# A change to a kernel

A Trainium2 kernel in raw Bass. Each change is traced through the code before it is run; then its result is given, and at the end why.

## The inputs

From the reference program:

~~~python
kernel_name = 'mk_xattn_ffn_d1_seqx_r4_1ac5d1'
~~~

The reference program's inputs, by name, type and shape:

~~~text
x: float32 [8, 256, 512]
ctx_2048: float32 [8, 256, 512]
_lenS2: int32 [8]
L0_xattn_w_q: float32 [512, 512]
L0_xattn_b_q: float32 [512]
L0_xattn_w_k: float32 [512, 512]
L0_xattn_b_k: float32 [512]
L0_xattn_w_v: float32 [512, 512]
L0_xattn_b_v: float32 [512]
L0_xattn_w_k_img: float32 [512, 512]
L0_xattn_b_k_img: float32 [512]
L0_xattn_w_v_img: float32 [512, 512]
L0_xattn_b_v_img: float32 [512]
L0_xattn_w_o: float32 [512, 512]
L0_xattn_b_o: float32 [512]
L0_xattn_g_q: float32 [512]
L0_xattn_g_k: float32 [512]
L0_xattn_g_k_img: float32 [512]
L0_ffn_router_weight: float32 [8, 512]
L0_ffn_router_bias: float32 [8]
L0_ffn_gate_up_proj: float32 [8, 512, 1024]
L0_ffn_gate_up_proj_bias: float32 [8, 1024]
L0_ffn_down_proj: float32 [8, 512, 512]
L0_ffn_down_proj_bias: float32 [8, 512]
~~~

## The kernel

This version passes the check below. Parts that the changes do not touch are left out, as marked.

~~~python
from contextlib import ExitStack
import numpy as np
import concourse.bass as bass
from concourse import mybir
F32 = mybir.dt.float32
F32R = mybir.dt.float32r
BF16 = mybir.dt.bfloat16
U32 = mybir.dt.uint32
I32 = mybir.dt.int32
ALU = mybir.AluOpType
ACT = mybir.ActivationFunctionType
AX = mybir.AxisListType.X
B = 8
S = 256
D = 512
NH = 16
HD = 32
C = 4
NE = 8
T = 2048
LN_EPS = 1e-5
RMS_EPS = 1e-6
SCALE = 1.0 / float(np.sqrt(np.float32(HD)))
ALPHA = 1.702
LIMIT = 7.0
NT = 23
ER = 2048
RW = 520
SKIP = 4096
TR = NE * ER // 128
GW = 2048
DW = 2056
def program(nc, x, ctxT, wqkvo, bias, bd3, rwT, wga, wgb, wd, cst, cm, out):
    qs = [nc.dram_tensor(f"qs{b}", (2, HD, NH * S), F32, kind="Internal").ap() for b in range(B)]
    ks = [nc.dram_tensor(f"ks{b}", (2, HD, NH * S), F32, kind="Internal").ap() for b in range(B)]
    vs = [nc.dram_tensor(f"vs{b}", (128, 2 * D), F32, kind="Internal").ap() for b in range(B)]
    hb = nc.dram_tensor("hb", (T, RW), F32, kind="Internal").ap()
    slot = nc.dram_tensor("slot", ((TR + 1) * 128, 1), F32, kind="Internal").ap()
    with ExitStack() as top:
        queues = {n: [] for n in ("tensor", "vector", "scalar", "gpsimd", "sync")}
        done = {n: top.enter_context(nc.semaphore(f"done_{n}")) for n in ("tensor", "vector", "scalar", "gpsimd")}
# ... lines 42 to 44 left out
        def op(eng, fn, *waits):
            count[eng] += 1
            queues[eng].append((fn, [w for w in waits if w is not None], done[eng], 1))
            return (done[eng], count[eng])
        def pe(fn, *waits):
            return op("tensor", fn, *waits)
        def dve(fn, *waits):
            return op("vector", fn, *waits)
        def act(fn, *waits):
            return op("scalar", fn, *waits)
        def pool(fn, *waits):
            return op("gpsimd", fn, *waits)
        def dma(eng, key, fn, *waits):
            if key not in dsem:
                dsem[key] = top.enter_context(nc.semaphore(f"d_{key}"))
                dcount[key] = 0
            dcount[key] += 16
            queues[eng].append((fn, [w for w in waits if w is not None], dsem[key], 16))
            return (dsem[key], dcount[key])
        def load(key, dst, src, *waits, eng="sync"):
            return dma(eng, key, lambda e: e.dma_start(dst, src), *waits)
        def sb(ctx, name, shape, dt=F32):
            return ctx.enter_context(nc.sbuf_tensor(name, shape, dt))
        bank = [top.enter_context(nc.psum_tensor(f"bank{i}", [128, 512], F32)) for i in range(8)]
# ... lines 69 to 86 left out
        IOTA = cmt[:, 0:32].rearrange("p (t j e) -> p t j e", t=2, j=2)
        IO8 = cmt[:, 0:8]
        EBASE = cmt[:, 32:40]
        RB = cmt[:, 40:56]
        PIDX = cmt[:, 56:57]
        MH = cmt[0:24, 57:58]
        ML = cmt[0:24, 58:59]
        TI8 = cmt[:, 136:136 + 8 * NT].rearrange("p (i e) -> p i e", e=8)
        IT8 = cmt[:, 320:320 + 8 * NT].rearrange("p (i e) -> p i e", e=8)
        TOK = cmt[:, 504:520]
        SPT = cmt[:, 60:61]
        SPR = cmt[:, 61:62]
# ... lines 99 to 102 left out
        def mm3(o, lh, ll, rh, rl):
            def emit(e):
                n = len(lh)
                last = None
                for c in range(n):
                    for j, (a, b) in enumerate(((lh[c], rh[c]), (lh[c], rl[c]), (ll[c], rh[c]))):
                        last = nc.tensor.matmul(o, a, b, start=(c == 0 and j == 0), stop=(c == n - 1 and j == 2))
                return last
            return emit
        def transposes(o, src, n, np_=128, w=128):
            def emit(e):
                for k in range(n):
                    last = nc.tensor.transpose(o[:, k * np_:(k + 1) * np_], src[:, k * w:(k + 1) * w],
                                               ident[0:np_, 0:np_])
                return last
            return emit
        def split_psum(hi, lo, src, ready, *waits):
            th = act(lambda e: e.activation(hi, src, ACT.Copy), ready, *waits)
            tl = dve(lambda e: e.tensor_tensor(lo, src, hi.bitcast(F32), ALU.subtract), th)
            return th, tl
# ... lines 123 to 131 left out
        with ExitStack() as ctx:
            WH = [sb(ctx, f"wh{i}", [128, C * D], F32R) for i in range(3)] + [whi3]
            WL = [sb(ctx, f"wl{i}", [128, C * D], F32R) for i in range(3)] + [wlo3]
# ... lines 135 to 163 left out
            def load_batch(b):
                p = b % 2
                x_in[b] = load(f"x{p}", xt[p][:], x[b * S:(b + 1) * S, :].rearrange("(t p) d -> p t d", p=128), x_free[p])
                c_in[b] = load(f"c{p}", cr[p][:], ctxT[b], *c_free[p])
# ... lines 168 to 170 left out
            def load_w(i, p, *waits):
                return load(f"w{p}", wraw[p][:], wqkvo[i], *waits)
            def split_w(i, p, ready):
                th = act(lambda e: e.activation(WH[i][:], wraw[p][:], ACT.Copy), ready)
                tl = dve(lambda e: e.tensor_tensor(WL[i][:], wraw[p][:], WH[i][:].bitcast(F32), ALU.subtract), th)
                w_t[i] = (th, tl)
                return tl
# ... lines 178 to 187 left out
            def mbank():
                ring["m"] += 1
                return (ring["m"] - 1) % 4
            def tbank():
                ring["t"] += 1
                return 4 + (ring["t"] - 1) % 4
# ... lines 194 to 209 left out
            def ln_transposes(b):
                p = b % 2
                for t in range(2):
                    k = tbank()
                    g = pe(transposes(bank[k], hn[t], 4), ln_t[(b, t)], t_id, *free[k])
                    hn_free[t] = g
                    src = bank[k][:].rearrange("p (c n) -> p c n", c=4)
                    th, tl = split_psum(hth[p][:, :, t * 128:(t + 1) * 128], htl[p][:, :, t * 128:(t + 1) * 128],
                                        src, g, ht_free[p])
                    free[k] = [th, tl]
                ht_t[b] = (th, tl)
            def ctx_split(b):
                p = b % 2
                th = act(lambda e: e.activation(cth[p][:], cr[p][:], ACT.Copy), c_in[b], ct_free[p])
                tl = dve(lambda e: e.tensor_tensor(ctl[p][:], cr[p][:], cth[p][:].bitcast(F32), ALU.subtract), th)
                ct_t[b] = (th, tl)
                c_free[p] = [th, tl]
# ... lines 227 to 235 left out
            def bd_split():
                th = act(lambda e: e.activation(bdh[:], bdr[:], ACT.Copy), t_bd)
                tl = dve(lambda e: e.tensor_tensor(bdl[:], bdr[:], bdh[:].bitcast(F32), ALU.subtract), th)
                tm = dve(lambda e: e.tensor_scalar(bdl[:], bdl[:], ML, None, ALU.mult), tl, t_cm)
                return dve(lambda e: e.scalar_tensor_tensor(out=bds[:], in0=bdh[:].bitcast(F32), scalar=MH, in1=bdl[:],
                                                            op0=ALU.mult, op1=ALU.add), tm)
# ... lines 242 to 273 left out
            def normalise(kind, u, r_):
                return dve(lambda e: e.scalar_tensor_tensor(out=pf[u][:], in0=pf[u][:], scalar=sr[u][:, 0:1],
                                                            in1=bi[3 + kind][:], op0=ALU.mult, op1=ALU.mult), r_)
            def to_heads(b, kind, t, u, n_):
                k = tbank()
                g = pe(transposes(bank[k], pf[u], 4), n_, *free[k])
                pf_free[u] = g
                src = bank[k][:].rearrange("p (c n) -> p c n", c=4)
                th, tl = split_psum(qth[kind][:, :, t * 128:(t + 1) * 128], qtl[kind][:, :, t * 128:(t + 1) * 128],
                                    src, g, qt_free[kind])
                free[k] = [th, tl]
                return th, tl
            def store_heads(b, kind, th, tl):
                dst = (qs if kind == 0 else ks)[b]
                for n, (tile, tok) in enumerate(((qth[kind], th), (qtl[kind], tl))):
                    for h4 in range(4):
                        o = dst[n].rearrange("d (h m) -> d h m", h=4)[:, h4, :]
                        i = tile[32 * h4:32 * h4 + 32, :, :].bitcast(F32).rearrange("p c n -> p (c n)")
                        z = load(f"s{kind}", o, i, tok)
                qt_free[kind] = z
                (q_out if kind == 0 else k_out)[b] = z
            for b in range(B):
# ... lines 296 to 303 left out
                _, _ = project(b, 2, 0)
# ... lines 305 to 326 left out
        with ExitStack() as ctx:
# ... lines 328 to 357 left out
            M = sb(ctx, "M", [128, 2, NE], BF16)
# ... lines 359 to 369 left out
            for i in range(3):
                one_t.append(dve(lambda e, i=i: e.memset(kst[i][96:97, :, :].bitcast(F32), 1.0), *(over_a if i == 0 else ())))
            def load_stacks(b):
                i = b % 3
                w = list(st_free[i])
                for n, (dst, src, tok, part) in enumerate(((qst, qs, q_out, (0, 0, 1)), (kst, ks, k_out, (0, 1, 0)))):
                    for quad, plane in enumerate(part):
                        st_in[b] = load(f"st{i}", dst[i][32 * quad:32 * quad + 32, :, :].bitcast(F32)
                                        .rearrange("p h n -> p (h n)"), src[b][plane], tok[b], *w)
                v_in[b] = load(f"vb{i}", vb[i][:], vs[b], v_out[b], *w)
# ... lines 380 to 383 left out
            def head(b, cb, h4):
                return h4 * 4 + cb
            def score_max(b, n):
                cb, h4 = divmod(n, 4)
                s_ = head(b, cb, h4)
                i = b % 3
                k = n % 2
                def emit(e):
                    for t in range(2):
                        last = nc.tensor.matmul(bank[k][:, t * 256:(t + 1) * 256],
                                                qst[i][0:96, s_, t * 128:(t + 1) * 128], kst[i][0:96, s_, :],
                                                start=True, stop=True)
                    return last
                g = pe(emit, st_in[b], *free[k])
                d_ = dve(lambda e: e.tensor_reduce(mx[b % 2][:, :, n], bank[k][:].rearrange("p (t n) -> p t n", t=2),
                                                   AX, ALU.max), g, *mx_free[b % 2])
                free[k] = [d_]
                mx_t[(b, n // 8)] = d_
            def send_max(b, half_):
                k = 7
                def emit(e):
                    for t in range(2):
                        last = nc.tensor.transpose(bank[k][0:8, t * 128:(t + 1) * 128],
                                                   mx[b % 2][:, t, 8 * half_:8 * half_ + 8], ident[:])
                    return last
                g = pe(emit, mx_t[(b, half_)], *free[k])
                if half_:
                    mx_free[b % 2] = [g]
                a_ = act(lambda e: e.activation(nm[half_][:].rearrange("h t n -> h (t n)"), bank[k][0:8, 0:256],
                                                ACT.Copy, scale=-1.0), g, m_in.get((b - 1, half_)))
                free[k] = [a_]
                row = qst[b % 3][96:97, :, :].bitcast(F32).rearrange("p (h c) n -> p c h n", c=4)
                for j in range(2):
                    m_in[(b, half_)] = load(f"m{half_}", row[:, 2 * half_ + j, :, :],
                                            nm[half_][4 * j:4 * j + 4, :, :].rearrange("h t n -> h (t n)"), a_)
            pt_free = [None] * 6
            pt_t = {}
            pn = [0]
            def probs(b, n):
                cb, h4 = divmod(n, 4)
                s_ = head(b, cb, h4)
                i = b % 3
                k = 2 + n % 2
                u = pn[0] % 6
                pn[0] += 1
                def emit(e):
                    for t in range(2):
                        last = nc.tensor.matmul(bank[k][:, t * 256:(t + 1) * 256],
                                                kst[i][0:97, s_, t * 128:(t + 1) * 128], qst[i][0:97, s_, :],
                                                start=True, stop=True)
                    return last
                g = pe(emit, st_in[b], m_in[(b, n // 8)], one_t[2], *free[k])
                a_ = act(lambda e: e.activation(pt[u][:], bank[k][:], ACT.Exp, scale=SCALE), g, pt_free[u])
                free[k] = [a_]
                pt_t[(b, n)] = (u, a_)
                return g
            o_t = {}
# ... lines 441 to 443 left out
            def values(b, g4):
# ... lines 445 to 448 left out
                def emit(e):
                    for half_ in range(2):
                        for t in range(2):
                            for j in range(4):
                                lhs = onef[:] if half_ else vb[b % 3][:, t * D + g4 * 128 + 32 * j:t * D + g4 * 128 + 32 * j + 32]
                                last = nc.tensor.matmul(bank[k][32 * j:32 * j + 32, half_ * 256:half_ * 256 + 256], lhs,
                                                        pt[us[j][0]][:, t * 256:(t + 1) * 256],
                                                        start=(t == 0), stop=(t == 1))
                    return last
# ... lines 458 to 462 left out
                free[k] = [m_]
                h_ = act(lambda e: e.activation(oh_[b % 2][:, g4, :], of[f][:], ACT.Copy), m_, o_free[b % 2])
                l_ = pool(lambda e: e.tensor_tensor(ol_[0][:, g4, :], of[f][:], oh_[b % 2][:, g4, :].bitcast(F32),
                                                    ALU.subtract), h_, o_free[(b + 1) % 2])
                of_free[f] = l_
                o_t[b] = (h_, l_)
                return g
            xb_free = [None, None]
# ... lines 471 to 477 left out
            def load_x(b):
                for t in range(2):
                    xb_in[(b, t)] = load(f"xb{t}", xb[t][:], x[b * S + t * 128:b * S + (t + 1) * 128, :], xb_free[t],
                                         *(over_a if b == 0 else ()))
            def out_project(b, t):
                k = 6 + t
# ... lines 484 to 490 left out
                p_ = pool(lambda e: e.tensor_tensor(xb[t][:], xb[t][:], bo[:], ALU.add), xb_in[(b, t)], b_in)
                a_ = dve(lambda e: e.tensor_tensor(xb[t][:], bank[k][:], xb[t][:], ALU.add), g, p_)
                free[k] = [a_]
                s_ = dve(lambda e: e.bn_stats(st6B[:], xb[t][:]), a_)
                s_ = dve(lambda e: e.bn_aggr(mvB[:], st6B[:]), s_)
                v_ = dve(lambda e: e.tensor_scalar(veB[:], mvB[:, 1:2], LN_EPS, None, ALU.add), s_)
                r_ = pool(lambda e: e.tensor_tensor(rsB[:], veB[:], half[:, 0:1], ALU.pow), v_, nm_free[0])
                n_ = dve(lambda e: e.tensor_scalar(nmB[:], mvB[:, 0:1], rsB[:, 0:1], -1.0, ALU.mult, ALU.mult), r_, nm_free[0])
                h_ = act(lambda e: e.activation(hr[t][:, 0:512], xb[t][:], ACT.Identity, scale=rsB[:, 0:1],
                                                bias=nmB[:, 0:1]), n_, hr_free[t])
                nm_free[0] = h_
                x2_t[(b, t)] = a_
                h2_t[(b, t)] = h_
            h2t_free = [None]
            def router_turn(b, t):
                k = 7
                g = pe(transposes(bank[k], hr[t], 4), h2_t[(b, t)], *free[k])
                a_ = act(lambda e: e.activation(h2t[:], bank[k][:], ACT.Copy), g, h2t_free[0])
                free[k] = [a_]
                h2t_t[0] = a_
            h2t_t = [None]
            def router(b, t):
                k = 6
                def emit(e):
                    for c in range(C):
                        last = nc.tensor.matmul(bank[k][:, t * 8:t * 8 + 8], h2t[:, c * 128:(c + 1) * 128],
                                                rw[:, c * NE:(c + 1) * NE], start=(c == 0), stop=(c == C - 1))
                    return last
                g = pe(emit, h2t_t[0], t_rw, *free[k])
                h2t_free[0] = g
                free[k] = [g]
                lg_t[(b, t)] = g
# ... lines 523 to 525 left out
            def choose(b):
# ... lines 527 to 530 left out
                for t in range(2):
                    m_ = dve(lambda e, t=t: e.max(m8[:, t, :], lg[:, t, :]), c_)
                d_ = dve(lambda e: e.tensor_tensor(dd[:], m8[:, :, 1], m8[:, :, 0], ALU.subtract), m_)
                e_ = act(lambda e: e.activation(ee[:], dd[:], ACT.Exp), d_)
                for t in range(2):
                    i_ = dve(lambda e, t=t: e.max_index(ix[:, t, :], m8[:, t, :], lg[:, t, :]), m_)
# ... lines 537 to 539 left out
                M_ = dve(lambda e: e.tensor_tensor(M[:], oht[:, :, 0, :], oht[:, :, 1, :], ALU.add), o_, rk[0])
                s_ = dve(lambda e: e.tensor_scalar(se[:], ee[:], 1.0, None, ALU.add), e_)
                w_ = dve(lambda e: e.reciprocal(wa[:], se[:]), s_)
                w2_ = dve(lambda e: e.tensor_tensor(wb[:], ee[:], wa[:], ALU.mult), w_)
                for t in range(2):
                    a_ = dve(lambda e, t=t: e.tensor_scalar(tmp8[:, t, :], oht[:, t, 0, :], wa[:, t:t + 1], None, ALU.mult), w_)
                for t in range(2):
                    y_ = dve(lambda e, t=t: e.scalar_tensor_tensor(out=hr[t][:, 512:520], in0=oht[:, t, 1, :],
                                                                   scalar=wb[:, t:t + 1], in1=tmp8[:, t, :],
                                                                   op0=ALU.mult, op1=ALU.add), a_, w2_, *([hr_free[t]]))
                for t in range(2):
                    z_ = dve(lambda e, t=t: e.tensor_copy(sc3[:, t, 0, :].bitcast(F32R), hr[t][:, 512:520]), y_, s3_free[0])
                for t in range(2):
                    z1 = dve(lambda e, t=t: e.tensor_copy(sc3[:, t, 1, :], sc3[:, t, 0, :]), z_)
                    z2 = dve(lambda e, t=t: e.tensor_tensor(sc3[:, t, 2, :], hr[t][:, 512:520], sc3[:, t, 0, :], ALU.subtract), z_)
                return M_, y_, z2
            s3_free = [None]
            s3t_free = [None]
            def rank(b, M_, y_, z2):
                k = 7
                def emit(e):
                    r = bank[k]
                    nc.tensor.matmul(r[:, 0:8], tri[:], M[:, 0, :], start=True, stop=True)
                    nc.tensor.matmul(r[:, 8:16], tri[:], M[:, 1, :], start=True, stop=False)
                    nc.tensor.matmul(r[:, 8:16], ones[:], M[:, 0, :], start=False, stop=True)
                    nc.tensor.matmul(r[:, 16:24], ones[:], M[:, 0, :], start=True, stop=False)
                    return nc.tensor.matmul(r[:, 16:24], ones[:], M[:, 1, :], start=False, stop=True)
# ... lines 567 to 573 left out
                q_ = dve(lambda e: e.tensor_tensor(pr[:], oht[:], pos[:].unsqueeze(2).to_broadcast([128, 2, 2, NE]), ALU.mult), p_)
                r_ = dve(lambda e: e.tensor_reduce(sl[:], pr[:].rearrange("p t j e -> p (t j) e"), AX, ALU.add), q_)
                i_ = dve(lambda e: e.tensor_copy(si[b % 2][:], sl[:]), r_, si_free[b % 2])
                for t in range(2):
                    for j in range(2):
                        n = 2 * t + j
                        z = dma("gpsimd", f"sc{b % 2}", lambda e, n=n, t=t: e.indirect_dma_start(
                            slot, bass.IndirectOffsetOnAxis(ap=si[b % 2][:, n:n + 1], axis=0),
                            TOK[:, 2 * b + t:2 * b + t + 1], None), i_, t_slot)
                    hr_free[t] = load(f"hr{t}", hb[b * S + t * 128:b * S + (t + 1) * 128, :], hr[t][:], y_)
                si_free[b % 2] = z
            run_t = [None]
            def add_bias(b, z2):
                k = 6
                def emit(e):
                    for t in range(2):
                        last = nc.tensor.transpose(bank[k][0:24, t * 128:(t + 1) * 128],
                                                   sc3[:, t, :, :].rearrange("p a e -> p (a e)"), ident[:])
                    return last
                g = pe(emit, z2, *free[k])
                s3_free[0] = g
                a_ = act(lambda e: e.activation(s3t[:], bank[k][0:24, 0:256], ACT.Copy), g, s3t_free[0])
                free[k] = [a_]
                for t in range(2):
                    k = 7 - t
                    g = pe(lambda e, t=t, k=k: nc.tensor.matmul(bank[k][:], s3t[:, t * 128:(t + 1) * 128], bds[:],
                                                                start=True, stop=True), a_, t_bds, *free[k])
                    d_ = dve(lambda e, t=t, k=k: e.tensor_tensor(ob[t][:], bank[k][:], xb[t][:], ALU.add), g, ob_free[t])
                    free[k] = [d_]
                    xb_free[t] = d_
                    ob_free[t] = load(f"ob{t}", out[b * S + t * 128:b * S + (t + 1) * 128, :], ob[t][:], d_)
                s3t_free[0] = g
                base_out.append(ob_free[0])
                base_out.append(ob_free[1])
            load_stacks(0)
            load_x(0)
            load_stacks(1)
            load_stacks(2)
            for step in range(-1, B + 1):
                bB, bC, bD = step + 1, step, step - 1
                for n in range(NH):
# ... lines 615 to 622 left out
                    if 0 <= bD:
                        if n == 1:
                            gv = values(bD, 3)
                            if bD + 3 < B:
                                st_free[bD % 3] = [gv]
                                load_stacks(bD + 3)
                        elif n == 4:
                            out_project(bD, 0)
                        elif n == 5:
                            out_project(bD, 1)
                        elif n == 7:
                            router_turn(bD, 0)
                        elif n == 8:
                            router(bD, 0)
                            router_turn(bD, 1)
                        elif n == 10:
                            router(bD, 1)
                            M_, y_, z2 = choose(bD)
                        elif n == 12:
                            rank(bD, M_, y_, z2)
                        elif n == 14:
                            add_bias(bD, z2)
                            if bD + 1 < B:
                                load_x(bD + 1)
                    if 0 <= bC < B and n >= 5 and n % 4 == 1:
                        values(bC, n // 4 - 1)
            over_b = [(done[n], count[n]) for n in ("tensor", "vector", "scalar", "gpsimd")] + base_out[-2:] + \
                     [(dsem[k], dcount[k]) for k in ("sc0", "sc1", "hr0", "hr1")]
        wo_ctx.close()
        with ExitStack() as ctx:
            raw = [sb(ctx, f"raw{i}", [128, DW]) for i in range(3)]
            wh = [sb(ctx, f"eh{i}", [128, 3, GW], F32R) for i in range(2)]
            wl = [sb(ctx, f"el{i}", [128, 3, GW], F32R) for i in range(2)]
            gb = [sb(ctx, f"gb{i}", [128, 8]) for i in range(2)]
            xs = [sb(ctx, f"xs{i}", [128, 2, RW]) for i in range(2)]
            xh = [sb(ctx, f"xh{i}", [128, C, S], F32R) for i in range(2)]
            xl = [sb(ctx, f"xl{i}", [128, C, S], F32R) for i in range(2)]
            ga = [sb(ctx, f"ga{i}", [128, S]) for i in range(2)]
            up = [sb(ctx, f"up{i}", [128, S]) for i in range(2)]
            sg = [sb(ctx, f"sg{i}", [128, S]) for i in range(2)]
            ah = [sb(ctx, f"ah{i}", [128, C, S], F32R) for i in range(2)]
            al = [sb(ctx, f"al{i}", [128, C, S], F32R) for i in range(2)]
            ys = [sb(ctx, f"ys{i}", [128, D]) for i in range(2)]
            ww = [sb(ctx, f"ww{i}", [128, 2]) for i in range(2)]
            pw = sb(ctx, "pw", [128, 2, NE])
            gk = sb(ctx, "gk", [128, 4])
            gj = sb(ctx, "gj", [128, NE])
            gi = sb(ctx, "gi", [128, 1], U32)
            tab = sb(ctx, "tab", [2 * NT, 128])
            ids = sb(ctx, "ids", [128, 2 * NT])
            ti = sb(ctx, "ti", [128, 2 * NT], U32)
            cn = sb(ctx, "cn", [128, NE])
            ci = sb(ctx, "ci", [128, NE], I32)
            cj = sb(ctx, "cj", [128, NE], I32)
            nt = sb(ctx, "nt", [128, NE])
            en = sb(ctx, "en", [128, NE])
            sn = sb(ctx, "sn", [128, NE])
            b8 = sb(ctx, "b8", [128, NT, NE])
            Ei = sb(ctx, "Ei", [128, NT])
            ohE = sb(ctx, "ohE", [128, NT, NE])
            e0 = sb(ctx, "e0", [128, 1])
            pd = sb(ctx, "pd", [128, NT])
            gx = sb(ctx, "gx", [128, 2 * NT], U32)
            wx = sb(ctx, "wx", [128, NT], U32)
            ba = sb(ctx, "ba", [128, NT])
            def bc(ap, n):
                return ap.unsqueeze(2).to_broadcast([128, NT, n])
            def ch(fn, *w):
                last[0] = dve(fn, last[0], *w)
                return last[0]
            last = [run_t[0]]
            ch(lambda e: e.tensor_tensor(cn[:], run[:], EBASE, ALU.subtract), *over_b)
            ch(lambda e: e.tensor_scalar(ci[:], cn[:], 255.0, None, ALU.add))
            ch(lambda e: e.tensor_scalar(cj[:], ci[:], 8, None, ALU.logical_shift_right))
            ch(lambda e: e.tensor_copy(nt[:], cj[:]))
            ch(lambda e: e.tensor_tensor_scan(en[:], onef[:, 0:NE], nt[:], 0.0, ALU.mult, ALU.add), t_onef)
            ch(lambda e: e.tensor_tensor(sn[:], en[:], nt[:], ALU.subtract))
            ch(lambda e: e.tensor_tensor(b8[:], TI8, en[:].unsqueeze(1).to_broadcast([128, NT, NE]), ALU.is_ge))
            ch(lambda e: e.tensor_reduce(Ei[:], b8[:], AX, ALU.add))
            ch(lambda e: e.tensor_tensor(ohE[:], IT8, bc(Ei[:], NE), ALU.is_equal))
            ch(lambda e: e.tensor_scalar(gj[:], en[:], SPT, None, ALU.is_le))
            ch(lambda e: e.tensor_reduce(gk[:, 0:1], gj[:], AX, ALU.add))
            ch(lambda e: e.tensor_scalar(gj[:], IO8, gk[:, 0:1], None, ALU.is_equal))
            ch(lambda e: e.tensor_tensor(gj[:], gj[:], sn[:], ALU.mult))
            ch(lambda e: e.tensor_reduce(gk[:, 1:2], gj[:], AX, ALU.add))
            ch(lambda e: e.tensor_scalar(gk[:, 2:3], gk[:, 0:1], float(ER // 128), SPR, ALU.mult, ALU.add))
            ch(lambda e: e.scalar_tensor_tensor(out=gk[:, 3:4], in0=gk[:, 1:2], scalar=-2.0, in1=gk[:, 2:3],
# ... lines 710 to 712 left out
            t_tab = dma("gpsimd", "tab", lambda e: e.indirect_dma_start(
                tab[:], None, slot.rearrange("(a n) o -> a (n o)", n=128),
                bass.IndirectOffsetOnAxis(ap=gi[0:2 * NT, :], axis=0)), t_gi, *over_b)
            ch(lambda e: e.tensor_scalar(e0[:], Ei[:, 0:1], -float(NE), None, ALU.add))
            ch(lambda e: e.tensor_scalar(pd[:], Ei[:], float(NE), e0[:, 0:1], ALU.is_equal, ALU.mult))
# ... lines 718 to 720 left out
            t_wx = ch(lambda e: e.tensor_copy(wx[:], ba[:]))
            g_ids = pe(lambda e: nc.tensor.transpose(bank[0][:, 0:2 * NT], tab[:], ident[0:2 * NT, 0:2 * NT]), t_tab, *free[0])
            ch(lambda e: e.tensor_copy(ids[:], bank[0][:, 0:2 * NT]), g_ids)
            free[0] = [last[0]]
            t_ti = ch(lambda e: e.tensor_copy(ti[:], ids[:]))
            ch(lambda e: e.tensor_scalar(ids[:], ids[:], float(T - 1), None, ALU.min))
            t_gx = ch(lambda e: e.tensor_copy(gx[:], ids[:]))
            raw_free = [None] * 3
            wh_free = [[None] * 3, [None] * 3]
            gb_free = [None, None]
            xs_free = [[], []]
            xs_in = {}
            w_ok = {}
            rn = [0]
            def gather(key, dst, src, idx, *w):
                return dma("gpsimd", key, lambda e: e.indirect_dma_start(
                    dst, None, src, bass.IndirectOffsetOnAxis(ap=idx, axis=0)), *w)
            def fetch_x(i):
                for r in range(2):
                    z = gather(f"xs{i % 2}", xs[i % 2][:, r, :], hb, gx[:, 2 * i + r:2 * i + r + 1], t_gx, *xs_free[i % 2],
                               *(over_b if i < 2 else ()))
                xs_in[i] = z
            def fetch_w(i, part):
                src = (wga, wgb, wd)[part]
                n = GW if part < 2 else DW
                z = gather(f"raw{part}", raw[part][:, 0:n], src, wx[:, i:i + 1], t_wx, *(raw_free[part] or ()),
                           *(over_b if i == 0 else ()))
                w_in[(i, part)] = z
            w_in = {}
            def split_expert(i, part):
                p = i % 2
                z = w_in[(i, part)]
                th = act(lambda e: e.activation(wh[p][:, part, :], raw[part][:, 0:GW], ACT.Copy), z, wh_free[p][part])
                tl = dve(lambda e: e.tensor_tensor(wl[p][:, part, :], raw[part][:, 0:GW], wh[p][:, part, :].bitcast(F32),
                                                   ALU.subtract), th)
                toks = [th, tl]
                if part == 2:
                    tb = dve(lambda e: e.tensor_copy(gb[p][:], raw[2][:, GW:DW]), z, *(gb_free[p] or ()))
                    toks.append(tb)
                raw_free[part] = toks
                w_ok[(i, part)] = toks
            x_ok = {}
            xh_free = [None, None]
            ww_free = [None, None]
            ww_t = {}
            def turn_x(i):
                p = i % 2
                for r in range(2):
                    k = 4 + r
                    g = pe(transposes(bank[k], xs[p][:, r, :], 4), xs_in[i], *free[k])
                    th, tl = split_psum(xh[p][:, :, r * 128:(r + 1) * 128], xl[p][:, :, r * 128:(r + 1) * 128],
                                        bank[k][:].rearrange("p (c n) -> p c n", c=4), g, xh_free[p])
                    free[k] = [th, tl]
                a_ = dve(lambda e: e.tensor_tensor(pw[:], xs[p][:, :, 512:520],
                                                   ohE[:, i, :].unsqueeze(1).to_broadcast([128, 2, NE]), ALU.mult), xs_in[i])
                ww_t[i] = dve(lambda e: e.tensor_reduce(ww[p][:], pw[:], AX, ALU.add), a_, ww_free[p])
                xs_free[p] = [g, a_]
                x_ok[i] = (th, tl)
            a_ok = {}
            a_free = [None, None]
            ga_free = [None, None]
            up_free = [None, None]
            sg_free = [None, None]
            mn = [0]
            def gate_up(i, m):
                p = i % 2
                n = mn[0]
                mn[0] += 1
                k = n % 4
                q = n % 2
                def emit(e):
                    for h in range(2):
                        o = bank[k][:, h * 256:(h + 1) * 256]
                        for c in range(C):
                            off = (c % 2) * 1024 + h * 512 + m * 128
                            lh = wh[p][:, c // 2, off:off + 128]
                            ll = wl[p][:, c // 2, off:off + 128]
                            nc.tensor.matmul(o, lh, xh[p][:, c, :], start=(c == 0), stop=False)
                            nc.tensor.matmul(o, lh, xl[p][:, c, :], start=False, stop=False)
                            last_ = nc.tensor.matmul(o, ll, xh[p][:, c, :], start=False, stop=(c == C - 1))
                    return last_
                g = pe(emit, *x_ok[i], *w_ok[(i, 0)], *w_ok[(i, 1)], *free[k])
                if m == C - 1:
                    xh_free[p] = g
                    wh_free[p][0] = wh_free[p][1] = g
                tb = w_ok[(i, 2)][2]
                g_ = dve(lambda e: e.tensor_scalar(ga[q][:], bank[k][:, 0:256], gb[p][:, m:m + 1], LIMIT, ALU.add, ALU.min),
                         g, tb, ga_free[q])
                s_ = act(lambda e: e.activation(sg[q][:], ga[q][:], ACT.Sigmoid, scale=ALPHA), g_, sg_free[q])
                u_ = act(lambda e: e.activation(up[q][:], bank[k][:, 256:512], ACT.Identity, bias=gb[p][:, 4 + m:5 + m]),
                         g, tb, up_free[q])
                free[k] = [u_, g_]
                gb_free[p] = (u_, g_)
                v_ = dve(lambda e: e.tensor_scalar(up[q][:], up[q][:], LIMIT, -LIMIT, ALU.min, ALU.max), u_)
                y_ = dve(lambda e: e.scalar_tensor_tensor(out=up[q][:], in0=up[q][:], scalar=1.0, in1=ga[q][:],
                                                          op0=ALU.add, op1=ALU.mult), v_, g_)
                z_ = dve(lambda e: e.tensor_tensor(sg[q][:], up[q][:], sg[q][:], ALU.mult), y_, s_)
                h_ = act(lambda e: e.activation(ah[p][:, m, :], sg[q][:], ACT.Copy), z_, a_free[p])
                l_ = dve(lambda e: e.tensor_tensor(al[p][:, m, :], sg[q][:], ah[p][:, m, :].bitcast(F32), ALU.subtract), h_)
                ga_free[q] = z_
                up_free[q] = z_
                sg_free[q] = l_
                a_ok[i] = (h_, l_)
            ys_free = [None, None]
            add_t = [None]
            def down(i, r):
                p = i % 2
                k = 6 + r
                lh = [ah[p][:, c, r * 128:(r + 1) * 128] for c in range(C)]
                ll = [al[p][:, c, r * 128:(r + 1) * 128] for c in range(C)]
                rh = [wh[p][:, 2, c * D:(c + 1) * D] for c in range(C)]
                rl = [wl[p][:, 2, c * D:(c + 1) * D] for c in range(C)]
                g = pe(mm3(bank[k][:], lh, ll, rh, rl), *a_ok[i], *w_ok[(i, 2)], *free[k])
                a_ = act(lambda e: e.activation(ys[r][:], bank[k][:], ACT.Copy, scale=ww[p][:, r:r + 1]), g, ww_t[i], ys_free[r])
                free[k] = [a_]
                if r == 1:
                    wh_free[p][2] = g
                    a_free[p] = g
                    ww_free[p] = a_
                return a_
            def add_rows(i, toks):
                p = i % 2
                prev = add_t[0]
                for r in range(2):
                    z = dma("gpsimd", f"add{p}", lambda e, r=r: e.indirect_dma_start(
                        out, bass.IndirectOffsetOnAxis(ap=ti[:, 2 * i + r:2 * i + r + 1], axis=0), ys[r][:], None,
                        bounds_check=T - 1, oob_is_err=False, compute_op=ALU.add), toks[r], t_ti, *(prev or base_out))
                for r in range(2):
                    ys_free[r] = z
                add_t[0] = [z]
            fetch_x(0)
            for part in range(3):
                fetch_w(0, part)
            fetch_x(1)
            for part in range(3):
                split_expert(0, part)
            turn_x(0)
            for part in range(3):
                fetch_w(1, part)
            for i in range(NT + 1):
                if i < NT:
                    gate_up(i, 0)
                    if i + 1 < NT:
                        split_expert(i + 1, 0)
                        if i + 2 < NT:
                            fetch_w(i + 2, 0)
                    gate_up(i, 1)
                if i > 0:
                    toks = [down(i - 1, 0), down(i - 1, 1)]
                    add_rows(i - 1, toks)
                if i < NT:
                    if i + 1 < NT:
                        turn_x(i + 1)
                        if i + 2 < NT:
                            fetch_x(i + 2)
                        split_expert(i + 1, 1)
                        if i + 2 < NT:
                            fetch_w(i + 2, 1)
                    gate_up(i, 2)
                    if i + 1 < NT:
                        split_expert(i + 1, 2)
                        if i + 2 < NT:
                            fetch_w(i + 2, 2)
                    gate_up(i, 3)
            queues["sync"].append((None, [add_t[0][0]] + base_out[-2:], None, 0))
        block = top.enter_context(nc.Block())
        def drive(name):
            def body(e):
                seen = {}
                for fn, waits, sem, n in queues[name]:
                    for s, v in waits:
                        if seen.get(id(s), 0) < v:
                            e.wait_ge(s, v)
                            seen[id(s)] = v
                    if fn is not None:
                        fn(e).then_inc(sem, n)
            return body
        block.tensor(drive("tensor"))
        block.vector(drive("vector"))
        block.scalar(drive("scalar"))
        block.gpsimd(drive("gpsimd"))
        block.sync(drive("sync"))
def constants():
    p = np.arange(128)
    cst = np.zeros((2, 128, 128), np.float32)
    cst[0] = np.eye(128)
    cst[1] = p[:, None] < p[None, :]
    cm = np.zeros((128, 520), np.float32)
    cm[:, 0:32] = np.tile(np.arange(8), 4)
    cm[:, 32:40] = np.arange(8) * ER
    cm[:, 56] = p
    cm[:, 57] = (p < 8) | (p >= 16)
    cm[:, 58] = (p >= 8) & (p < 16)
    cm[:, 60] = p // 2
    cm[:, 61] = p
    i = np.arange(NT)
    cm[:, 136:136 + 8 * NT] = np.repeat(i, 8)
    cm[:, 320:320 + 8 * NT] = np.tile(np.arange(8), NT)
    cm[:, 504:520] = p[:, None] + 128 * np.arange(16)[None, :]
    return cst, cm
def kernel(**inputs):
    import concourse.bacc as _bacc
    from concourse import mybir as _mybir
    from concourse.bass_utils import run_bass_kernel_spmd as _run
    g = {k: np.asarray(v) for k, v in inputs.items()}
    a = "L0_xattn_"
    f = "L0_ffn_"
    cst, cm = constants()
    cm[:, 40:56] = np.tile(g[f + "router_bias"], 2)[None, :]
    gu = g[f + "gate_up_proj"].reshape(NE, C, 128, C, 128, 2).transpose(0, 2, 1, 5, 3, 4).reshape(NE * 128, C, 1024)
    dn = g[f + "down_proj"].reshape(NE, C, 128, D).transpose(0, 2, 1, 3).reshape(NE * 128, C * D)
    gbias = g[f + "gate_up_proj_bias"].reshape(NE, C, 128, 2).transpose(0, 2, 3, 1).reshape(NE * 128, 8)
    arrays = {
        "in_x": g["x"].reshape(T, D),
        "in_ctxT": g["ctx_2048"].transpose(0, 2, 1).reshape(B, C, 128, S).transpose(0, 2, 1, 3).reshape(B, 128, C * S),
        "in_w": np.stack([g[a + n].T.reshape(C, 128, D).transpose(1, 0, 2).reshape(128, C * D)
                          for n in ("w_q", "w_k_img", "w_v_img", "w_o")]),
        "in_bias": np.stack([np.broadcast_to(g[a + n], (128, D))
                             for n in ("b_q", "b_k_img", "b_v_img", "g_q", "g_k_img", "b_o")]),
        "in_bd3": np.concatenate([g[f + "down_proj_bias"]] * 3),
        "in_rwT": g[f + "router_weight"].T.reshape(C, 128, NE).transpose(1, 0, 2).reshape(128, C * NE),
        "in_wga": gu[:, 0:2].reshape(NE * 128, GW),
        "in_wgb": gu[:, 2:4].reshape(NE * 128, GW),
        "in_wd": np.concatenate([dn, gbias], axis=1),
        "in_cst": cst,
        "in_cm": cm,
    }
    arrays = {k: np.ascontiguousarray(v) for k, v in arrays.items()}
    nc = _bacc.Bacc("TRN2", target_bir_lowering=False, num_devices=1)
    args = [nc.dram_tensor(k, v.shape, _mybir.dt.from_np(v.dtype), kind="ExternalInput").ap() for k, v in arrays.items()]
    args.append(nc.dram_tensor("out_0", (T, D), _mybir.dt.float32, kind="ExternalOutput").ap())
    program(nc, *args)
    r = _run(nc, [arrays], core_ids=[0])
    return r.results[0]["out_0"].reshape(B, S, D)
~~~

## The check

Each version is built for the chip and then run in the instruction-level simulator with its race detector on. The run must end, and the outputs must be finite and agree with the reference within bounds. A version can fail by a data race, a semaphore race, a deadlock, NaN or inf, wrong values, a read of memory that it has not written, or a refusal by the build. The simulator fills memory that was never written with NaN and refuses most reads of bytes that still belong to an earlier tile. The race detector takes semaphore waits and drains, with what follows from them, as order. Queue order serves between TensorE's matmuls and transposes, except in the row-tile case below; on another engine it does not order a compute instruction's write after an earlier compute instruction's read, whatever the distance. It also counts as data races, when nothing orders them, two engines on one PSUM bank and 32-partition quadrant, reads included; two matmuls from different row tiles of one tiling mode into one bank and quadrant; and two Pool instructions in which different Q7 cores both read or both write the same 16 partitions, the cores being counted from each operand's start partition. A wait on an engine's compute instruction covers its earlier compute instructions. Most reads of SBUF or PSUM bytes last written under another tensor's name are refused, padding included.

## Change 1, to the kernel above

~~~diff
--- before.py
+++ after.py
@@ -657,9 +657,9 @@
             xs = [sb(ctx, f"xs{i}", [128, 2, RW]) for i in range(2)]
             xh = [sb(ctx, f"xh{i}", [128, C, S], F32R) for i in range(2)]
             xl = [sb(ctx, f"xl{i}", [128, C, S], F32R) for i in range(2)]
-            ga = [sb(ctx, f"ga{i}", [128, S]) for i in range(2)]
-            up = [sb(ctx, f"up{i}", [128, S]) for i in range(2)]
-            sg = [sb(ctx, f"sg{i}", [128, S]) for i in range(2)]
+            ga = [sb(ctx, f"ga{i}", [128, S]) for i in range(3)]
+            up = [sb(ctx, f"up{i}", [128, S]) for i in range(3)]
+            sg = [sb(ctx, f"sg{i}", [128, S]) for i in range(3)]
             ah = [sb(ctx, f"ah{i}", [128, C, S], F32R) for i in range(2)]
             al = [sb(ctx, f"al{i}", [128, C, S], F32R) for i in range(2)]
             ys = [sb(ctx, f"ys{i}", [128, D]) for i in range(2)]
@@ -742,23 +742,28 @@
                 xs_in[i] = z
             def fetch_w(i, part):
                 src = (wga, wgb, wd)[part]
-                n = GW if part < 2 else DW
+                n = DW if part == 1 else GW
                 z = gather(f"raw{part}", raw[part][:, 0:n], src, wx[:, i:i + 1], t_wx, *(raw_free[part] or ()),
                            *(over_b if i == 0 else ()))
                 w_in[(i, part)] = z
             w_in = {}
-            def split_expert(i, part):
+            def split_high(i, part):
                 p = i % 2
-                z = w_in[(i, part)]
-                th = act(lambda e: e.activation(wh[p][:, part, :], raw[part][:, 0:GW], ACT.Copy), z, wh_free[p][part])
+                th = act(lambda e: e.activation(wh[p][:, part, :], raw[part][:, 0:GW], ACT.Copy), w_in[(i, part)],
+                         wh_free[p][part])
+                w_hi[(i, part)] = th
+            def split_low(i, part):
+                p = i % 2
+                th = w_hi[(i, part)]
+                if part == 1:
+                    tb = dve(lambda e: e.tensor_copy(gb[p][:], raw[1][:, GW:DW]), w_in[(i, 1)], *(gb_free[p] or ()))
                 tl = dve(lambda e: e.tensor_tensor(wl[p][:, part, :], raw[part][:, 0:GW], wh[p][:, part, :].bitcast(F32),
                                                    ALU.subtract), th)
-                toks = [th, tl]
-                if part == 2:
-                    tb = dve(lambda e: e.tensor_copy(gb[p][:], raw[2][:, GW:DW]), z, *(gb_free[p] or ()))
-                    toks.append(tb)
-                raw_free[part] = toks
-                w_ok[(i, part)] = toks
+                raw_free[part] = [th, tl]
+                w_ok[(i, part)] = [th, tl] + ([tb] if part == 1 else [])
+                if i + 1 < NT:
+                    fetch_w(i + 1, part)
+            w_hi = {}
             x_ok = {}
             xh_free = [None, None]
             ww_free = [None, None]
@@ -778,16 +783,15 @@
                 x_ok[i] = (th, tl)
             a_ok = {}
             a_free = [None, None]
-            ga_free = [None, None]
-            up_free = [None, None]
-            sg_free = [None, None]
-            mn = [0]
+            ga_free = [None] * 3
+            up_free = [None] * 3
+            sg_free = [None] * 3
+            stage = {}
             def gate_up(i, m):
                 p = i % 2
-                n = mn[0]
-                mn[0] += 1
+                n = C * i + m
                 k = n % 4
-                q = n % 2
+                q = n % 3
                 def emit(e):
                     for h in range(2):
                         o = bank[k][:, h * 256:(h + 1) * 256]
@@ -803,22 +807,38 @@
                 if m == C - 1:
                     xh_free[p] = g
                     wh_free[p][0] = wh_free[p][1] = g
-                tb = w_ok[(i, 2)][2]
+                tb = w_ok[(i, 1)][2]
                 g_ = dve(lambda e: e.tensor_scalar(ga[q][:], bank[k][:, 0:256], gb[p][:, m:m + 1], LIMIT, ALU.add, ALU.min),
                          g, tb, ga_free[q])
-                s_ = act(lambda e: e.activation(sg[q][:], ga[q][:], ACT.Sigmoid, scale=ALPHA), g_, sg_free[q])
                 u_ = act(lambda e: e.activation(up[q][:], bank[k][:, 256:512], ACT.Identity, bias=gb[p][:, 4 + m:5 + m]),
                          g, tb, up_free[q])
+                s_ = act(lambda e: e.activation(sg[q][:], ga[q][:], ACT.Sigmoid, scale=ALPHA), g_, sg_free[q])
                 free[k] = [u_, g_]
                 gb_free[p] = (u_, g_)
+                stage[n] = (g_, u_, s_)
+            def activate(n):
+                i, m = divmod(n, C)
+                if not 0 <= i < NT:
+                    return
+                p = i % 2
+                q = n % 3
+                g_, u_, s_ = stage[n]
                 v_ = dve(lambda e: e.tensor_scalar(up[q][:], up[q][:], LIMIT, -LIMIT, ALU.min, ALU.max), u_)
                 y_ = dve(lambda e: e.scalar_tensor_tensor(out=up[q][:], in0=up[q][:], scalar=1.0, in1=ga[q][:],
                                                           op0=ALU.add, op1=ALU.mult), v_, g_)
                 z_ = dve(lambda e: e.tensor_tensor(sg[q][:], up[q][:], sg[q][:], ALU.mult), y_, s_)
                 h_ = act(lambda e: e.activation(ah[p][:, m, :], sg[q][:], ACT.Copy), z_, a_free[p])
-                l_ = dve(lambda e: e.tensor_tensor(al[p][:, m, :], sg[q][:], ah[p][:, m, :].bitcast(F32), ALU.subtract), h_)
                 ga_free[q] = z_
                 up_free[q] = z_
+                stage[n] = h_
+            def activate_low(n):
+                i, m = divmod(n, C)
+                if not 0 <= i < NT:
+                    return
+                p = i % 2
+                q = n % 3
+                h_ = stage[n]
+                l_ = dve(lambda e: e.tensor_tensor(al[p][:, m, :], sg[q][:], ah[p][:, m, :].bitcast(F32), ALU.subtract), h_)
                 sg_free[q] = l_
                 a_ok[i] = (h_, l_)
             ys_free = [None, None]
@@ -848,40 +868,36 @@
                 for r in range(2):
                     ys_free[r] = z
                 add_t[0] = [z]
-            fetch_x(0)
             for part in range(3):
                 fetch_w(0, part)
+            fetch_x(0)
             fetch_x(1)
-            for part in range(3):
-                split_expert(0, part)
+            for part in range(2):
+                split_high(0, part)
+                split_low(0, part)
             turn_x(0)
-            for part in range(3):
-                fetch_w(1, part)
             for i in range(NT + 1):
-                if i < NT:
-                    gate_up(i, 0)
-                    if i + 1 < NT:
-                        split_expert(i + 1, 0)
-                        if i + 2 < NT:
-                            fetch_w(i + 2, 0)
-                    gate_up(i, 1)
-                if i > 0:
-                    toks = [down(i - 1, 0), down(i - 1, 1)]
-                    add_rows(i - 1, toks)
-                if i < NT:
-                    if i + 1 < NT:
+                for m in range(C):
+                    n = C * i + m
+                    if i < NT:
+                        gate_up(i, m)
+                        if m == 0:
+                            split_high(i, 2)
+                        elif i + 1 < NT:
+                            if m < 3:
+                                split_high(i + 1, m - 1)
+                            if m > 1:
+                                split_low(i + 1, m - 2)
+                    if m == 1 and i < NT:
+                        split_low(i, 2)
+                    activate(n - 1)
+                    activate_low(n - 2)
+                    if m == 0 and i + 1 < NT:
                         turn_x(i + 1)
                         if i + 2 < NT:
                             fetch_x(i + 2)
-                        split_expert(i + 1, 1)
-                        if i + 2 < NT:
-                            fetch_w(i + 2, 1)
-                    gate_up(i, 2)
-                    if i + 1 < NT:
-                        split_expert(i + 1, 2)
-                        if i + 2 < NT:
-                            fetch_w(i + 2, 2)
-                    gate_up(i, 3)
+                    if m == 2 and i > 0:
+                        add_rows(i - 1, [down(i - 1, 0), down(i - 1, 1)])
             queues["sync"].append((None, [add_t[0][0]] + base_out[-2:], None, 0))
         block = top.enter_context(nc.Block())
         def drive(name):
@@ -940,8 +956,8 @@
         "in_bd3": np.concatenate([g[f + "down_proj_bias"]] * 3),
         "in_rwT": g[f + "router_weight"].T.reshape(C, 128, NE).transpose(1, 0, 2).reshape(128, C * NE),
         "in_wga": gu[:, 0:2].reshape(NE * 128, GW),
-        "in_wgb": gu[:, 2:4].reshape(NE * 128, GW),
-        "in_wd": np.concatenate([dn, gbias], axis=1),
+        "in_wgb": np.concatenate([gu[:, 2:4].reshape(NE * 128, GW), gbias], axis=1),
+        "in_wd": dn,
         "in_cst": cst,
         "in_cm": cm,
     }
~~~

### Trace

1. The diff, hunk by hunk.
 - `ga`, `up`, `sg` go from 2 to 3 tiles of `[128, S]`.
 - `fetch_w` takes `DW` columns for part 1 and `GW` for the others.
 - `split_expert` becomes `split_high` (ACT) and `split_low` (DVE). The `gb` copy moves to `raw[1]`, and `fetch_w(i + 1, part)` is issued inside `split_low`.
 - The free lists get 3 entries, `stage` appears, and `n = C * i + m`, `q = n % 3`.
 - In `gate_up`, `tb` comes from part 1, and `u_` is queued before `s_`. The tail moves to `activate` and `activate_low`.
 - The prologue and main loop are reordered: `turn_x(i + 1)` at m=0, `down(i - 1, ...)` at m=2.
 - Host: `gbias` moves from `in_wd` to `in_wgb`.

2. Space. Three extra tiles of 1024 bytes add 3072 bytes per partition. The printed phase tensors come to about 181,000 bytes: raw 24,672, wh and wl 98,304, xs 8,320, xh and xl 16,384, the nine ga/up/sg tiles 9,216, ah and al 16,384, ys 4,096, and roughly 3.3 KB of small ones. The usable limit is about 212,992. The top-level tensors are partly left out, so the total cannot be formed, but growth is small.

3. Gather shapes. `in_wgb` is now 2048+8 = 2056 columns and part 1 reads `raw[1][:, 0:2056]`. `in_wd` is 2048 columns and part 2 reads `raw[2][:, 0:2048]`. All `raw` tiles are `DW` wide. The `gb` copy reads `raw[1][:, GW:DW]` after `w_in[(i, 1)]`, so those bytes are written first.

4. Does refilling `raw[1]` overtake the `gb` copy, now that `raw_free` is only `[th, tl]`? `tb` is queued on DVE before `tl`, and a wait on `tl` covers the earlier DVE instruction. This one is ordered.

5. Weight tiles, trip i=1. `split_high(2, 0)` at m=1 and `split_high(2, 1)` at m=2 write `wh[0]` after `wh_free[0]`, set by `gate_up(0, 3)`. `split_high(1, 2)` at i=1, m=0 writes `wh[1]` part 2, with no earlier reader. At i=2, m=0, part 2 of `wh[0]` waits for `down(0, 1)`, issued at i=1, m=2. The `wl` writes wait on `th`, which carries the same order. `w_in[(1, 2)]` exists from `split_low(0, 2)` at i=0, m=1.

6. Three-slot rings. `gate_up(3, in ring terms n=3)` reuses slot 0. `activate(0)` ran at n=1 and `activate_low(0)` at n=2, so `ga_free`, `up_free` and `sg_free` hold `z_` and `l_` of n=0. `z_` waits on `y_` and `s_`, and `l_` waits on `h_`, so every reader is covered. `activate(-1)` gives i=-1 and returns. At i=23, m=0 and m=1 finish n=91, then m=2 runs `down(22)`.

7. `ah`/`al`: `activate(4i)` is queued at i, m=1, after `down(i - 2)` at i-1, m=2 set `a_free`. `a_ok[i - 1]` holds the m=3 tokens by i, m=1. Closed by `z_, a_free[p]`.

8. PSUM in `gate_up`. Bank `k` holds the gate half in columns 0:256 and the up half in 256:512. `g_` is a DVE read of `bank[k][:, 0:256]`, waiting on `g, tb, ga_free[q]`. `u_` is an ACT read of `bank[k][:, 256:512]`, waiting on `g, tb, up_free[q]`. Both span four quadrants of one bank. What orders them?

9. Before the change, `s_` stood ahead of `u_` on ACT and waited on `g_`. ACT is a strict FIFO and `drive` emits that `wait_ge` before `s_`, so `u_` could not begin before `g_` completed. After the change `u_` comes first, and the wait on `g_` belongs to `s_`, behind it.

10. Do other waits supply the order? At n=0: `g` is the PE token; `tb` is `w_ok[(0, 1)][2]`, a DVE instruction queued before `g_`; `up_free[0]` is None. The earlier ACT instructions waited for DVE or DMA work older than `g_`. In the other direction, `g_` waits on no ACT token at or after `u_`. At n=5, bank 1, `up_free[2]` is `z_` of n=2, again older than `g_`. The last, n=91 in bank 3, has the same form. Nothing orders the pair in any `gate_up`.

11. The Trainium skill's PSUM page says two engines on one bank and quadrant collide even on disjoint columns, reads against reads included, and the check counts it. Both instructions become ready on the same matmul completion, so they naturally overlap too. The first instance is `bank[0]` at `gate_up(0, 0)`.

12. `ww` after the reorder. `turn_x(i + 1)` at m=0 writes `ww[(i + 1) % 2]`, and `down(i - 1)` at m=2 reads the same slot. At i=1, `turn_x(2)` writes `ww[0]` and `down(0)` then scales by it. Its `ww_free[0]` is still None. Is this a race? `down(0)`'s matmul waits on `l_` of n=3, a DVE instruction queued at i=1, m=1, after the `ww` write. Therefore the read is ordered after the overwrite, and it deterministically uses tile 2's weights. Tiles 0 to 20 are affected; 21 and 22 are not. This gives wrong finite values.

13. Remaining places. `turn_x(2)` writes `xh[0]` after `xh_free[0]` from `gate_up(0, 3)`; `fetch_x(3)` waits on `xs_free[1]` from `turn_x(1)`. Banks 4 and 5 serve `turn_x`, where DVE's `tl` waits for ACT's `th`; banks 6 and 7 serve `down`. Every wait names an already queued instruction, so no cycle arises. The `raw` semaphores reach 32 only after both consumers of 16 are done. First writes in the phase follow `over_b` through the gathers or the DVE chain.

14. Weighing. Two faults exist. The unordered ACT and DVE reads of one PSUM bank appear at the first `gate_up`, on every schedule as far as waits go, and the detector would report them during the run. The stale `ww` scaling would show only in the final comparison. The forecast is a data race, a PSUM bank conflict between `g_` and `u_`, with wrong values behind it.

Verdict before the run: it fails with a data race (chance of passing: 2 in 100).

### Result

The version failed with a data race.

~~~text
PsumBankConflict: PSUM bank conflict (core 0): Activation READ(bank0) and the earlier DVE READ(bank0) both use PSUM bank 0, partitions 0-31, and nothing orders them: the earlier instruction is DVE instruction #779 and engine Activation is only synchronized with DVE instructions through #776.
Prior Instruction I-7345 : DVE TensorScalarPtr wait:S[done_tensor]>=484 out=[dt.float32@ga0_set:[[256, 128], [1, 256]]] in=[dt.float32@bank0_set:[[512, 128], [1, 256]], dt.float32@gb0_set:[[8, 128], [1, 1]], 7] op0=AluOpType.add reverse0=False op1=AluOpType.min reverse1=False apply_transpose=False is_tensor_scalar_addr=False is_scalar_tensor_tensor=False is_tensor_tensor_scan=False negate_second_output=False  update:S[done_vector]++1
Current Instruction I-9221 : ACT Activation wait:S[done_vector]>=773 out=[dt.float32@up0_set:[[256, 128], [1, 256]]] in=[dt.float32@bank0_set+256:[[512, 128], [1, 256]], dt.float32@gb0_set+4:[[8, 128], [1, 1]], 1, 0] func=ActivationFunctionType.Identity  update:S[done_scalar]++1
~~~

## Trying a fix

Steps 8 to 11 found this race: ACT's `up0` read of `bank0` follows DVE #779, the `ga0` read, while ACT has only #776. `u_` must wait on `g_`. Step 12's early `ww` overwrite needs a third slot, keeping `turn_x` early.

~~~diff
--- before.py
+++ after.py
@@ -664,5 +664,5 @@
             al = [sb(ctx, f"al{i}", [128, C, S], F32R) for i in range(2)]
             ys = [sb(ctx, f"ys{i}", [128, D]) for i in range(2)]
-            ww = [sb(ctx, f"ww{i}", [128, 2]) for i in range(2)]
+            ww = [sb(ctx, f"ww{i}", [128, 2]) for i in range(3)]
             pw = sb(ctx, "pw", [128, 2, NE])
             gk = sb(ctx, "gk", [128, 4])
@@ -767,5 +767,5 @@
             x_ok = {}
             xh_free = [None, None]
-            ww_free = [None, None]
+            ww_free = [None] * 3
             ww_t = {}
             def turn_x(i):
@@ -779,5 +779,5 @@
                 a_ = dve(lambda e: e.tensor_tensor(pw[:], xs[p][:, :, 512:520],
                                                    ohE[:, i, :].unsqueeze(1).to_broadcast([128, 2, NE]), ALU.mult), xs_in[i])
-                ww_t[i] = dve(lambda e: e.tensor_reduce(ww[p][:], pw[:], AX, ALU.add), a_, ww_free[p])
+                ww_t[i] = dve(lambda e: e.tensor_reduce(ww[i % 3][:], pw[:], AX, ALU.add), a_, ww_free[i % 3])
                 xs_free[p] = [g, a_]
                 x_ok[i] = (th, tl)
@@ -812,5 +812,5 @@
                          g, tb, ga_free[q])
                 u_ = act(lambda e: e.activation(up[q][:], bank[k][:, 256:512], ACT.Identity, bias=gb[p][:, 4 + m:5 + m]),
-                         g, tb, up_free[q])
+                         g, g_, tb, up_free[q])
                 s_ = act(lambda e: e.activation(sg[q][:], ga[q][:], ACT.Sigmoid, scale=ALPHA), g_, sg_free[q])
                 free[k] = [u_, g_]
@@ -852,10 +852,10 @@
                 rl = [wl[p][:, 2, c * D:(c + 1) * D] for c in range(C)]
                 g = pe(mm3(bank[k][:], lh, ll, rh, rl), *a_ok[i], *w_ok[(i, 2)], *free[k])
-                a_ = act(lambda e: e.activation(ys[r][:], bank[k][:], ACT.Copy, scale=ww[p][:, r:r + 1]), g, ww_t[i], ys_free[r])
+                a_ = act(lambda e: e.activation(ys[r][:], bank[k][:], ACT.Copy, scale=ww[i % 3][:, r:r + 1]), g, ww_t[i], ys_free[r])
                 free[k] = [a_]
                 if r == 1:
                     wh_free[p][2] = g
                     a_free[p] = g
-                    ww_free[p] = a_
+                    ww_free[i % 3] = a_
                 return a_
             def add_rows(i, toks):
~~~

The direct wait separates the two bank reads in every `gate_up`. With three `ww` slots, `turn_x(i + 1)` writes the slot last read by `down(i - 2)`, already queued one trip earlier, so `down(i - 1)` keeps its weights. The extra tile holds 8 bytes per partition. `g_` is queued before `u_`, so no wait cycle arises. The reuse of the single `pw` tile is ordered through ACT tokens. A fault in left-out lines or an unseen space limit remains the main risk. Chance of passing: 90 in 100.

The patched version passed the check.

The pass confirms the patch with both repairs together; neither was tested alone, and the patched version was not run on a chip. The `g_` wait cures the bank race and the third `ww` slot cures the overwrite. Given up is only the overlap of `g_` and `u_`, which was the fault; the early `turn_x` and `u_` ahead of `s_` stay. "the `ga0` read" is wrong: #779 reads `bank0` and writes `ga0`.

## Why change 1 failed

The deciding rule is in the check: two engines on one PSUM bank and 32-partition quadrant need an order, reads included, and disjoint columns are no excuse. Before the change `s_`, which waits on `g_`, stood in front of `u_` on ACT's in-order queue and shielded it. For `ww`, a slot may be rewritten only after its last reader; the old loop queued `down(i - 1)` ahead of `turn_x(i + 1)`.

The Trainium skill's PSUM page measured overlapping ScalarE and VectorE reads as `PSUM_COLLISION` with mostly wrong data, so on a chip the two reads could return wrong data whenever they overlap.

The trace in hindsight. The forecast was right, by the true cause. Steps 8 to 10 decided it: step 9 found that `s_` had shielded `u_`, and step 10 found no other wait that supplies the order. The message confirms the first instance named in step 11.

The second fault, in step 12, is real in the code, for tiles 0 to 20. The failing run stopped before the final comparison, so its effect was never shown.

No verdict rested on left-out lines; step 2 left its total open because of them.

To carry over. When a change reorders two instructions on an in-order engine, check whether the one now in front relied on a wait of the other, above all where another engine reads a different half of the same PSUM bank.
